# A change to a kernel

A Trainium2 kernel in raw Bass. Each change is traced through the code before it is run; then its result is given, and at the end why.

## The inputs

From the reference program:

~~~python
kernel_name = 'mk_lm_tower_d1_tok_ids1024_r4_835627'
~~~

The reference program's inputs, by name, type and shape:

~~~text
x: int32 [4, 512]
L0_tok_weight: float32 [256, 50257]
L0_tok_bias: float32 [256]
L0_attn_Wq: float32 [256, 128]
L0_attn_Wk: float32 [256, 128]
L0_attn_Wv: float32 [256, 256]
L0_attn_Wgk1: float32 [256, 16]
L0_attn_Wgk2: float32 [16, 128]
L0_attn_bgk2: float32 [128]
L0_attn_Wg: float32 [256, 256]
L0_attn_gnw: float32 [16]
L0_attn_Wo: float32 [256, 256]
L0_ffn_wq: float32 [256, 256]
L0_ffn_wk: float32 [256, 256]
L0_ffn_wv: float32 [256, 256]
L0_ffn_wo: float32 [256, 256]
L0_ffn_w_router: float32 [256, 8]
L0_ffn_wg: float32 [8, 256, 704]
L0_ffn_wu: float32 [8, 256, 704]
L0_ffn_wd: float32 [8, 704, 256]
L0_ffn_g1: float32 [256]
L0_ffn_g2: float32 [256]
~~~

## The kernel

This version passes the check below. Parts that the changes do not touch are left out, as marked.

~~~python
from contextlib import ExitStack
import numpy as np
import concourse.bass as bass
from concourse import mybir
ALU = mybir.AluOpType
ACT = mybir.ActivationFunctionType
AX = mybir.AxisListType
F32 = mybir.dt.float32
F16 = mybir.dt.float16
I32 = mybir.dt.int32
P = 128
B, T, D = 4, 512, 256
KC = D // P
TT = T // P
NT = B * TT
H = 16
DK, DV = 8, 16
# ... lines 18 to 21 left out
UH, U = 8, B * H // 8
VW = UH * (HD + 1) + 32 - (HD + 1)
ST = 64
X, HID, TOP = 8, 704, 2
HC = [(c * P, min(P, HID - c * P)) for c in range(-(-HID // P))]
XT = (NT * P * TOP + X * (P - 1)) // P
# ... lines 28 to 32 left out
def shape_constants():
# ... lines 34 to 42 left out
    rows = H * DK
    e_reset = np.ones((X, NT), np.float32)
    e_reset[:, 0] = 0
    f = lambda a: np.ascontiguousarray(a, np.float32)
    parts = [
# ... lines 48 to 53 left out
        ("rank8", f(np.broadcast_to(X - np.arange(X), (P, X)))),
        ("ereset", f(np.broadcast_to(e_reset.reshape(-1), (P, X * NT)))),
        ("xreset", f(np.broadcast_to(np.float32([0] + [1] * (X - 1)), (P, X)))),
# ... lines 57 to 62 left out
    first = [
        ("subreset", f(np.broadcast_to(gate, (P, T)))),
        ("headblock", f(np.arange(rows)[:, None] // DK == np.arange(H * DV)[None, :] // DV)),
        ("headmean", f((heads[:, None] == heads[None, :]) / DV)),
        ("headmask", f((np.arange(rows)[:, None] // DK) % HPG == np.arange(HPG)[None, :])),
    ]
    half = [
        ("ident16", np.eye(P)),
        ("future_k", np.where(i[None, :] > i[:, None], NEVER, 0)),
# ... lines 72 to 75 left out
    at, where = 0, {}
# ... lines 77 to 84 left out
        self.tensor, self.words, self.at = tensor, words, 0
# ... lines 86 to 113 left out
    def __init__(self, eng, sem, base=0):
        self.eng, self.sem, self.base, self.n = eng, sem, base, 0
# ... lines 116 to 119 left out
def linear_attention(nc, ctx, s):
# ... lines 121 to 135 left out
    ks = ar.take(TT, P)
# ... lines 137 to 148 left out
    ps, c = s.psum, s.const
# ... lines 150 to 154 left out
    sem = {n: ctx.enter_context(nc.semaphore("gla_" + n)) for n in names}
# ... lines 156 to 223 left out
    def _(eng):
# ... lines 225 to 232 left out
        def project(bank, w, n, name):
            for k in range(KC):
                m = eng.matmul(ps[0:n, bank, :], w[:, k, :], xT[:, k, :], start=k == 0, stop=k == KC - 1)
# ... lines 236 to 256 left out
        def chunks(b):
            eng.wait_ge(sem["v"], (b + 1) * TT)
            eng.wait_ge(sem["kst"], b + 1)
            for t in range(TT):
                m = eng.transpose(ps[:, 0, t * P:(t + 1) * P], ks[:, t, :], c("ident"))
# ... lines 262 to 266 left out
            def scores(t):
                for i, k in enumerate((ka, kb)):
# ... lines 269 to 278 left out
            for t in range(TT):
# ... lines 280 to 284 left out
                cols = slice(t * P, (t + 1) * P)
                for g in range(G):
                    eng.wait_ge(sem["att"], b * TT * G + t * G + g + 1)
                    for j in (0, 2, 1, 3):
                        pair = (g * HPG + j) // 2
                        rows = slice(32 * (pair % 4), 32 * (pair % 4) + 32)
                        m = eng.matmul(ps[rows, 4 + pair // 4, cols],
                                       vz[:, t, pair, 2 * (j % 2):2 * (j % 2) + 2, :].rearrange("p a d -> p (a d)"),
                                       att[:, g, j, :], start=j % 2 == 0, stop=True, skip_group_check=True)
                    m.then_inc(sem["used"], 1)
                if t:
                    eng.wait_ge(sem["sadd"], b * (TT - 1) + t)
                    for k in range(KC):
                        m = eng.matmul(ps[:, 4 + k, cols], state[:, t % 2, k * P:(k + 1) * P], qi[:, t, :],
                                       start=False, stop=True, skip_group_check=True)
# ... lines 300 to 327 left out
    def _(eng):
# ... lines 329 to 359 left out
        def queries_and_keys(b):
# ... lines 361 to 375 left out
            lo, hi = slice(0, SUB), slice(SUB, P)
# ... lines 377 to 381 left out
            o.after(eng.tensor_tensor(ks[:, :, hi], kp[:, :, hi], eo[:, :, hi], ALU.mult))
            eng.tensor_tensor(ks[:, :, lo], kb[:, :, lo], ei[:, :, P - 1:P].broadcast_to([P, TT, SUB]),
# ... lines 384 to 389 left out
            m.then_inc(sem["qx"], 1)
            o.after(eng.tensor_copy(qi[:, :, lo], qd[:, :, lo]))
            o.after(eng.tensor_tensor(qi[:, :, hi], qd[:, :, hi], ei[:, :, SUB - 1:SUB].broadcast_to([P, TT, SUB]),
                                      ALU.mult))
            o.after(eng.tensor_tensor(dec.unsqueeze(2), ei[:, :, SUB - 1:SUB], ei[:, :, P - 1:P], ALU.mult))
        def gate(b):
            for k in range(KC):
                eng.wait_ge(sem["th"], b * KC + k + 1)
                eng.scalar_tensor_tensor(sg[:, k, :], th, 1.0, ps[:, 6 + k, :], ALU.add, ALU.mult)\
                   .then_inc(sem["sg"], 1)
                eng.wait_ge(sem["sg"], b * KC + k + 1)
        def chunks(b):
            for t in range(TT):
                for g in range(G):
                    n = t * G + g
                    eng.wait_ge(sem["ap"], b * TT * G + n + 1)
                    if t:
                        eng.wait_ge(sem["used"], b * TT * G + n - G + 1)
                    eng.tensor_tensor(att[:, g, :, :], ps[:, g, :].rearrange("p (j n) -> p j n", j=HPG),
                                      spread(c("upto"), 1, HPG), ALU.mult).then_inc(sem["att"], 1)
                    if g == 1 and t < TT - 1:
                        eng.wait_ge(sem["sp"], b * (TT - 1) + t + 1)
                        own = dstate if t else state[:, 1, :]
                        m = eng.tensor_tensor(own, ps[:, 7, 0:D], c("headblock"), ALU.mult)
                        if t:
                            o.after(m)
                            m = eng.scalar_tensor_tensor(state[:, (t + 1) % 2, :], state[:, t % 2, :],
                                                         dec[:, t:t + 1], dstate, ALU.mult, ALU.add)
                        m.then_inc(sem["sadd"], 1)
                        eng.wait_ge(sem["sadd"], b * (TT - 1) + t + 1)
                if b + 1 < B and t == 1:
                    moments(b + 1)
                if b + 1 < B and t == 2:
                    layernorm(b + 1)
        def normalise(b):
            for k in range(KC):
                eng.wait_ge(sem["rinv"], b * KC + k + 1)
                o.after(eng.scalar_tensor_tensor(ogT[:, k, :], oT(k), s.gnw_half, ogT[:, k, :], ALU.mult, ALU.mult))
                eng.tensor_tensor(ogT[:, k, :], ogT[:, k, :], sg[:, k, :], ALU.mult).then_inc(sem["og"], 1)
        def add_outputs(b):
            for i in range(2):
                eng.wait_ge(sem["yp"], b * 2 + i + 1)
                hh = s.h[:, b * TT + 2 * i:b * TT + 2 * i + 2, :]
                eng.tensor_tensor(hh, hh, ps[:, 4 + i, :].rearrange("p (t d) -> p t d", t=2),
                                  ALU.add).then_inc(sem["h"], 1)
        moments(0)
        layernorm(0)
        gate_bias(0)
        for b in range(B):
            queries_and_keys(b)
            gate(b)
            if b:
                add_outputs(b - 1)
            chunks(b)
            if b + 1 < B:
                gate_bias(b + 1)
            normalise(b)
        add_outputs(B - 1)
def softmax_attention(nc, ctx, s):
    ar = Arena(s.scratch, s.scratch_words)
    x = ar.take(TT, D)
    heads = ar.take(TT, D)
    n1T = ar.take(KC, T)
    oT = ar.take(KC, T)
    nT = oT
    qk = ar.take(2, 2 * UH * HD)
    rot = ar.take(2 * UH * HD)
    sq = ar.take(TT, UH, ST, dtype=F16)
    sk = ar.take(TT, UH, ST, dtype=F16)
    qT = ar.take(2, UH // 2, T, dtype=F16)
    kT = ar.take(2, UH // 2, T, dtype=F16)
    va = ar.take(2, TT, VW)
    vh = va[:, :, :, 0:UH * (HD + 1)].rearrange("p u t (h d) -> p u t h d", h=UH)
    pT = ar.take(2, 10 * P)
    oq = ar.take(T)
    mx = ar.take(TT, UH)
    rden = ar.take(TT, 4)
    stats, mv, rn = ar.take(TT, 6), ar.take(B, TT, 2), ar.take(B, 2, TT)
    ssq, r2 = ar.take(TT), ar.take(TT)
    junk = ar.take(D)
    stage = ar.take(2, HID)
# ... lines 471 to 476 stand in the diff
             "n2", "nTp", "nT", "lp", "lg", "split", "w0", "w1", "dve", "act", "pool"]
    sem = {n: ctx.enter_context(nc.semaphore("att_" + n)) for n in names}
    block = ctx.enter_context(nc.Block())
    has_next = lambda u: u + 1 < U
    new_sequence = lambda u: u >= 0 and u % 2 == 0 and u // 2 + 1 < B
    closing = lambda u: u >= 2 and u % 2 == 0
    routing_turn = lambda u: u >= 3 and u % 2
    @block.gpsimd
    def _(eng):
        o = Order(eng, sem["pool"])
        def split(n):
            eng.wait_ge(sem[f"w{n % 2}"], 16 * (n // 2 + 1))
            w, w16 = stage[:, n % 2, :], (s.wg, s.wu)[n % 2]
            o.after(eng.tensor_scalar(w, w, W_SCALE, None, ALU.mult))
            o.after(eng.tensor_copy(w16[:, n // 2, 0, :], w))
            eng.tensor_tensor(w16[:, n // 2, 1, :], w, w16[:, n // 2, 0, :], ALU.subtract).then_inc(sem["split"], 1)
        def norm_factors(b):
            eng.wait_ge(sem["mv"], b + 1)
            eng.tensor_scalar(rn[:, b, 0, :], mv[:, b, :, 1], 1e-5, None, ALU.add).then_inc(sem["pool"], 1)
            eng.tensor_scalar(rn[:, b, 1, :], mv[:, b, :, 1], 1.0 + 1e-6, 1e-11, ALU.mult, ALU.add)\
               .then_inc(sem["pool"], 1)
            o.n += 2
            eng.wait_ge(sem["pool"], o.n)
            r = rn[:, b].rearrange("p a t -> p (a t)")
            eng.tensor_tensor(r, r, c("powers")[:, 0:2 * TT], ALU.pow).then_inc(sem["rn"], 1)
        def rms_factors(b):
            eng.wait_ge(sem["ssq"], (b + 1) * TT)
            o.after(eng.tensor_scalar(r2, ssq, 1.0 / D, 1e-6, ALU.mult, ALU.add))
            eng.tensor_tensor(r2, r2, c("powers")[:, 0:TT], ALU.pow).then_inc(sem["r2"], 1)
        chunks = iter(range(2 * X * KC))
        def splits(n):
            for _ in range(n):
                split(next(chunks))
        norm_factors(0)
        for u in range(-1, U):
            splits(1 if u in (-1, U - 1) else 2)
            if new_sequence(u):
                norm_factors(u // 2 + 1)
            splits(1 if u in (-1, U - 1) else 2)
            if closing(u):
                rms_factors(u // 2 - 1)
        rms_factors(B - 1)
    @block.sync
    def _(eng):
        def store_tokens(b):
            eng.wait_ge(sem["n2"], (b + 1) * TT)
            eng.dma_start(s.tokens[b * TT * P:(b + 1) * TT * P, :].rearrange("(t p) d -> p t d", p=P),
                          s.n2[:, b * TT:(b + 1) * TT, :]).then_inc(s.tokens_out, 16)
        for n in range(2 * X * KC):
            if n >= 2:
                eng.wait_ge(sem["split"], n - 1)
            eng.dma_start(stage[:, n % 2, :], s.wgu_dram[n % 2][n // 2]).then_inc(sem[f"w{n % 2}"], 16)
            if n in (18, 26):
                store_tokens((n - 18) // 8)
        store_tokens(2)
        for b in range(3):
            eng.wait_ge(s.tokens_out, 16 * (b + 1))
            eng.wait_ge(sem["nTp"], (b + 1) * KC)
            for n in (2 * b, 2 * b + 1):
                s.load_down(eng, n)
        store_tokens(3)
    @block.scalar
    def _(eng):
        o = Order(eng, sem["act"])
        def n1_out(b, k):
            eng.wait_ge(sem["n1Tp"], b * KC + k + 1)
            eng.activation(n1T[:, k, :], ps[:, STK, :], ACT.Copy).then_inc(sem["n1T"], 1)
        def v_and_high(u, t):
            n = u * TT + t
            eng.wait_ge(sem["qkr"], n + 1)
            if u >= 2:
                eng.wait_ge(sem["pv"], (u - 1) * UH)
            hv = lambda a: a.rearrange("p (h d) -> p h d", d=HD)
            eng.activation(vh[:, u % 2, t, :, 0:HD], hv(ps[:, MAXB + t % 2, 2 * UH * HD:3 * UH * HD]), ACT.Copy)\
               .then_inc(sem["va"], 1)
            eng.wait_ge(sem["rope"], n + 1)
            if u:
                eng.wait_ge(sem["s2Tp"], u * 2)
            two = lambda a: a.rearrange("p h (j d) -> p h j d", d=HD)
            q, k = hv(qk[:, t % 2, 0:UH * HD]), hv(qk[:, t % 2, UH * HD:2 * UH * HD])
# ... lines 557 to 560 left out
        def stacks_out(u, t):
            eng.wait_ge(sem["sTp"], u * TT + t + 1)
            both = ps[:, STK, :].bitcast(F16).rearrange("p (s a n) -> p s a n", s=2, n=P)
            for i, dst in enumerate((qT, kT)):
                eng.activation(dst[:, u % 2, :, t * P:(t + 1) * P], both[:, i], ACT.Copy).then_inc(sem["stT"], 1)
        def shifted_q_out(u, ts):
            for t in ts:
                eng.wait_ge(sem["s2Tp"], u * 2 + t // 2 + 1)
                two = ps[:, (TAIL, STK)[t // 2], :].bitcast(F16).rearrange("p (s a n) -> p s a n", s=2, n=P)
                eng.activation(qT[:, u % 2, :, t * P:(t + 1) * P], two[:, t % 2], ACT.Copy).then_inc(sem["q2T"], 1)
        def exponentials(u, h):
            n = u * UH + h
# ... lines 573 to 584 left out
            if name == "oT" and b:
                eng.wait_ge(sem["lp"], b)
            if name == "nT":
                eng.wait_ge(sem["yp"], (b + 1) * 2)
            eng.activation(oT[:, k, :], ps[:, TAIL, :], ACT.Copy).then_inc(sem[name], 1)
        def squares(b):
            eng.wait_ge(sem["g"], (b + 1) * 2)
            for t in range(TT):
                eng.activation(junk, x[:, t, :], ACT.Square, accum_out=ssq[:, t:t + 1]).then_inc(sem["ssq"], 1)
                eng.wait_ge(sem["ssq"], b * TT + t + 1)
        def turn(u):
            def step(h):
                if u >= 0:
                    exponentials(u, h)
            step(0)
            if u >= 1:
                quad_out(2 * u - 1)
            step(1)
            if has_next(u):
                v_and_high(u + 1, 0)
                v_and_high(u + 1, 1)
            step(2)
            if has_next(u):
                stacks_out(u + 1, 0)
            if closing(u):
                tail_out("oT", u // 2 - 1, 0)
            step(3)
            if has_next(u):
                stacks_out(u + 1, 1)
            if closing(u):
                tail_out("oT", u // 2 - 1, 1)
            if routing_turn(u):
                tail_out("nT", (u - 3) // 2, 0)
            step(4)
            if u >= 0:
                quad_out(2 * u)
            if routing_turn(u):
                tail_out("nT", (u - 3) // 2, 1)
            if has_next(u):
                v_and_high(u + 1, 2)
                v_and_high(u + 1, 3)
            step(5)
            if has_next(u):
                stacks_out(u + 1, 2)
            step(6)
            if has_next(u):
                stacks_out(u + 1, 3)
            step(7)
            if new_sequence(u):
                n1_out(u // 2 + 1, 0)
            if closing(u):
                squares(u // 2 - 1)
            if new_sequence(u):
                n1_out(u // 2 + 1, 1)
            if has_next(u):
                shifted_q_out(u + 1, range(TT))
        for k in range(KC):
            n1_out(0, k)
        for u in range(-1, U):
            turn(u)
        quad_out(2 * U - 1)
        for k in range(KC):
            tail_out("oT", B - 1, k)
        squares(B - 1)
        for k in range(KC):
            tail_out("nT", B - 1, k)
    @block.tensor
    def _(eng):
        eng.wait_ge(s.att_w_in, s.att_w_n - 1)
        def n1_up(b, k):
            eng.wait_ge(sem["n1"], (b + 1) * TT)
            if k:
                eng.wait_ge(sem["n1T"], b * KC + k)
            elif b:
                eng.wait_ge(sem["stT"], 2 * (2 * b) * TT)
            for t in range(TT):
                m = eng.transpose(ps[:, STK, t * P:(t + 1) * P], s.n2[:, b * TT + t, k * P:(k + 1) * P], c("ident"))
            m.then_inc(sem["n1Tp"], 1)
        def project(u, t):
            n = u * TT + t
# ... lines 665 to 671 stand in the diff
            for k in range(KC):
                m = eng.matmul(ps[:, MAXB + t % 2, 0:3 * UH * HD], n1T[:, k, t * P:(t + 1) * P],
                               w[:, k, :, u % 2, :], start=k == 0, stop=k == KC - 1)
            m.then_inc(sem["pj"], 1)
        def stack_up(u, t):
            n = u * TT + t
            eng.wait_ge(sem["stk"], n + 1)
            if t:
                eng.wait_ge(sem["stT"], 2 * n)
            for i, stack in enumerate((sq, sk)):
                for a in range(UH // 2):
                    at_word = (i * UH // 2 + a) * P // 2
                    m = eng.transpose(ps[:, STK, at_word:at_word + P // 2].bitcast(F16),
                                      stack[:, t, 2 * a:2 * a + 2, :].rearrange("p h d -> p (h d)"), s.ident16)
            m.then_inc(sem["sTp"], 1)
# ... lines 687 to 702 stand in the diff
                if t == 0:
                    eng.wait_ge(sem["stT"], 2 * (u + 1) * TT)
                    eng.wait_ge(sem["n1T"], min((u + 1) // 2 + 1, B) * KC)
                for a in range(UH // 2):
                    at_word = (t % 2 * UH // 2 + a) * P // 2
                    m = eng.transpose(ps[:, (TAIL, STK)[t // 2], at_word:at_word + P // 2].bitcast(F16),
                                      sq[:, t, 2 * a:2 * a + 2, :].rearrange("p h d -> p (h d)"), s.ident16)
                if t % 2:
                    m.then_inc(sem["s2Tp"], 1)
        def scores(u, h):
            n = u * UH + h
            rows = slice((h % 2) * ST, (h % 2 + 1) * ST)
            if n:
                eng.wait_ge(sem["exp"], n)
            spot = lambda kt, w: ps[:, at[kt] // 4, at[kt] % 4 * P:(at[kt] % 4 + w) * P]
            for kt in range(TT):
                eng.matmul(spot(kt, TT - kt), kT[rows, u % 2, h // 2, kt * P:(kt + 1) * P],
                           qT[rows, u % 2, h // 2, kt * P:T], start=kt != 3, stop=True, skip_group_check=True)
            for kt in range(TT):
                m = eng.matmul(spot(kt, 1), s.ident16, s.future_q, start=False, stop=True, skip_group_check=True)
            m.then_inc(sem["pp"], 1)
        def weighted_values(u, h):
            n, j = u * UH + h, h % 4
            eng.wait_ge(sem["exp"], n + 1)
            if j == 0 and n:
                eng.wait_ge(sem["oq"], n // 4)
            for kt in range(TT):
                m = eng.matmul(ps[32 * j:32 * j + 32, OUT, kt * P:T],
                               va[:, u % 2, kt, h * (HD + 1):h * (HD + 1) + 32],
                               pT[:, n % 2, at[kt] * P:(at[kt] + TT - kt) * P],
                               start=kt == 0, stop=True, skip_group_check=True)
            m.then_inc(sem["pv"], 1)
        def queries_back(quad):
            eng.wait_ge(sem["oq"], quad + 1)
            if quad:
                eng.wait_ge(sem["on"], quad)
            for t in range(TT):
                m = eng.transpose(ps[:, TAIL, t * P:(t + 1) * P], oq[:, t * P:(t + 1) * P], c("ident"))
            m.then_inc(sem["oqTp"], 1)
        def heads_up(b, k):
            eng.wait_ge(sem["on"], 4 * (b + 1))
            if k:
                eng.wait_ge(sem["oT"], b * KC + k)
            for t in range(TT):
                m = eng.transpose(ps[:, TAIL, t * P:(t + 1) * P], heads[:, t, k * P:(k + 1) * P], c("ident"))
            m.then_inc(sem["oTp"], 1)
        def output_projection(b, i):
            eng.wait_ge(sem["oT"], (b + 1) * KC)
            for t in (2 * i, 2 * i + 1):
                for k in range(KC):
                    m = eng.matmul(ps[:, TAIL, (t % 2) * D:(t % 2 + 1) * D], oT[:, k, t * P:(t + 1) * P],
                                   s.wo[:, k, :], start=k == 0, stop=k == KC - 1)
            m.then_inc(sem["yp"], 1)
        def n2_up(b, k):
            eng.wait_ge(sem["n2"], (b + 1) * TT)
            if k:
                eng.wait_ge(sem["nT"], b * KC + k)
            for t in range(TT):
                m = eng.transpose(ps[:, TAIL, t * P:(t + 1) * P], s.n2[:, b * TT + t, k * P:(k + 1) * P], c("ident"))
            m.then_inc(sem["nTp"], 1)
        def router(b):
            eng.wait_ge(sem["nT"], (b + 1) * KC)
            for t in range(TT):
                for k in range(KC):
                    m = eng.matmul(ps[:, TAIL, t * X:(t + 1) * X], nT[:, k, t * P:(t + 1) * P], s.wr[:, k, :],
                                   start=k == 0, stop=k == KC - 1)
            m.then_inc(sem["lp"], 1)
        def turn(u):
            last = (u - 3) // 2
            def step(h):
                if u >= 0:
                    if h < UH - 1:
                        scores(u, h + 1)
                    weighted_values(u, h)
            if has_next(u):
                project(u + 1, 0)
            if u >= 0:
                eng.wait_ge(sem["q2T"], (u + 1) * TT)
                scores(u, 0)
            if has_next(u):
                project(u + 1, 1)
            step(0)
            if u >= 1:
                queries_back(2 * u - 1)
            step(1)
            if closing(u):
                heads_up(u // 2 - 1, 0)
            if has_next(u):
                stack_up(u + 1, 0)
                project(u + 1, 2)
                project(u + 1, 3)
            step(2)
            if closing(u):
                heads_up(u // 2 - 1, 1)
            if routing_turn(u):
                eng.wait_ge(sem["on"], 2 * u)
                n2_up(last, 0)
            if has_next(u):
                stack_up(u + 1, 1)
            step(3)
            if closing(u):
                output_projection(u // 2 - 1, 0)
            if routing_turn(u):
                n2_up(last, 1)
            if has_next(u):
                max_scores(u + 1, 0, HALVES[0])
            step(4)
            if has_next(u):
                max_scores(u + 1, 0, HALVES[1])
            if u >= 0:
                if closing(u):
                    eng.wait_ge(sem["g"], (u // 2 - 1) * 2 + 1)
                if routing_turn(u):
                    eng.wait_ge(sem["nT"], (last + 1) * KC)
                queries_back(2 * u)
            if has_next(u):
                stack_up(u + 1, 2)
                max_scores(u + 1, 1, HALVES[0])
            step(5)
            if has_next(u):
                max_scores(u + 1, 1, HALVES[1])
            if closing(u):
                eng.wait_ge(sem["on"], 2 * u + 1)
                output_projection(u // 2 - 1, 1)
            if routing_turn(u):
                eng.wait_ge(sem["on"], 2 * u + 1)
                router(last)
            if has_next(u):
                stack_up(u + 1, 3)
                max_scores(u + 1, 2, HALVES[0])
            step(6)
            if new_sequence(u):
                n1_up(u // 2 + 1, 0)
            if has_next(u):
                max_scores(u + 1, 2, HALVES[1])
            step(7)
            if has_next(u):
                max_scores(u + 1, 3, HALVES[0])
            if new_sequence(u):
                n1_up(u // 2 + 1, 1)
            if has_next(u):
                if u >= 0:
                    eng.wait_ge(sem["on"], 2 * u + 1)
                if closing(u):
                    eng.wait_ge(sem["g"], (u // 2) * 2)
                if routing_turn(u):
                    eng.wait_ge(sem["lg"], last + 1)
                shifted_q(u + 1, (0, 1))
                max_scores(u + 1, 3, HALVES[1])
                shifted_q(u + 1, (2, 3))
        for k in range(KC):
            n1_up(0, k)
        eng.wait_ge(s.att_w_in, s.att_w_n)
        for u in range(-1, U):
            turn(u)
        eng.wait_ge(sem["lg"], B - 1)
        queries_back(2 * U - 1)
        for k in range(KC):
            heads_up(B - 1, k)
        for i in range(2):
            if i:
                eng.wait_ge(sem["g"], (B - 1) * 2 + 1)
            output_projection(B - 1, i)
        eng.wait_ge(sem["g"], B * 2)
        for k in range(KC):
            n2_up(B - 1, k)
        router(B - 1)
    @block.vector
    def _(eng):
        eng.wait_ge(s.att_w_in, s.att_w_n - 1)
        o = Order(eng, sem["dve"])
        v3 = lambda a: a.rearrange("p (h d) -> p h d", d=HD)
        half = HD // 2
        def moments(b):
            for t in range(TT):
                eng.bn_stats(stats[:, t, :], s.h[:, b * TT + t, :]).then_inc(sem["dve"], 1)
            o.n += TT
            eng.wait_ge(sem["dve"], o.n)
            for t in range(TT):
                m = eng.bn_aggr(mv[:, b, t, :], stats[:, t, :])
                if t < TT - 1:
                    m.then_inc(sem["dve"], 1)
            o.n += TT - 1
            m.then_inc(sem["mv"], 1)
            eng.wait_ge(sem["mv"], b + 1)
            eng.wait_ge(sem["dve"], o.n)
        def normalised(b, factor, out, done):
            for t in range(TT):
                eng.tensor_scalar(out[:, t, :], s.h[:, b * TT + t, :], mv[:, b, t, 0:1], rn[:, b, factor, t:t + 1],
                                  ALU.subtract, ALU.mult).then_inc(sem[done], 1)
        def rmsnormed(b):
            eng.wait_ge(sem["rn"], b + 1)
            normalised(b, 1, s.n2[:, b * TT:(b + 1) * TT, :], "n1")
        def rotate(u, t):
            n = u * TT + t
            eng.wait_ge(sem["pj"], n + 1)
            if n >= 2:
                eng.wait_ge(sem["hi"], 2 * (n - 1))
            qkp = v3(ps[:, MAXB + t % 2, 0:2 * UH * HD])
            cos, sin = (c(name)[:, t * HD:(t + 1) * HD] for name in ("cos", "sin"))
            o.after(eng.tensor_tensor(v3(qk[:, t % 2]), qkp, spread(cos, 1, 2 * UH), ALU.mult))
            o.after(eng.tensor_tensor(v3(rot)[:, :, 0:half], qkp[:, :, half:HD], spread(sin[:, 0:half], 1, 2 * UH),
                                      ALU.mult))
            eng.tensor_tensor(v3(rot)[:, :, half:HD], qkp[:, :, 0:half], spread(sin[:, half:HD], 1, 2 * UH),
                              ALU.mult).then_inc(sem["qkr"], 1)
            eng.wait_ge(sem["qkr"], n + 1)
            eng.tensor_tensor(qk[:, t % 2], qk[:, t % 2], rot, ALU.add).then_inc(sem["rope"], 1)
            eng.wait_ge(sem["rope"], n + 1)
        def low_halves(u, t):
            n = u * TT + t
            eng.wait_ge(sem["hi"], 2 * n + 2)
            o.after(eng.memset(sq[:, t, :, 3 * HD:3 * HD + 1], 0.0))
            o.after(eng.scalar_tensor_tensor(sq[:, t, :, 2 * HD:3 * HD], v3(qk[:, t % 2, 0:UH * HD]), HD ** -0.5,
                                             sq[:, t, :, 0:HD], ALU.mult, ALU.subtract))
            eng.tensor_tensor(sk[:, t, :, HD:2 * HD], v3(qk[:, t % 2, UH * HD:2 * UH * HD]), sk[:, t, :, 0:HD],
# ... lines 918 to 928 stand in the diff
                eng.tensor_scalar(sq[:, t, :, 3 * HD:3 * HD + 1], mx[:, t, :].unsqueeze(2), -1.0, None, ALU.mult)\
                   .then_inc(sem["neg"], 1)
                eng.wait_ge(sem["neg"], u * TT + t + 1)
        def divided(quad):
            eng.wait_ge(sem["oqTp"], quad + 1)
            out = ps[:, TAIL, :].rearrange("p (t h d) -> p t h d", t=TT, h=4)
            o.after(eng.reciprocal(rden.unsqueeze(3), out[:, :, :, HD:HD + 1]))
            if quad >= 4:
                eng.wait_ge(sem["oTp"], quad // 4 * KC)
            q = quad % 4
            hq = heads[:, :, q * 4 * HD:(q + 1) * 4 * HD].rearrange("p t (h d) -> p t h d", h=4)
            eng.tensor_tensor(hq, out[:, :, :, 0:HD], spread(rden, 3, HD), ALU.mult).then_inc(sem["on"], 1)
            eng.wait_ge(sem["on"], quad + 1)
        def layernormed(b):
            eng.wait_ge(sem["ssq"], b * TT)
            normalised(b, 0, x, "x")
        def add_attention(b, i):
            eng.wait_ge(sem["yp"], b * 2 + i + 1)
            eng.wait_ge(sem["x"], (b + 1) * TT)
            x2 = x[:, 2 * i:2 * i + 2, :]
            eng.tensor_tensor(x2, x2, ps[:, TAIL, :].rearrange("p (t d) -> p t d", t=2), ALU.add)\
               .then_inc(sem["g"], 1)
            eng.wait_ge(sem["g"], b * 2 + i + 1)
        def n2_and_h(b):
            hb = s.h[:, b * TT:(b + 1) * TT, :]
            o.after(eng.tensor_tensor(hb, hb, x, ALU.add))
            eng.wait_ge(sem["r2"], b + 1)
            for t in range(TT):
                eng.scalar_tensor_tensor(s.n2[:, b * TT + t, :], x[:, t, :], r2[:, t:t + 1], s.g2,
                                         ALU.mult, ALU.mult).then_inc(sem["n2"], 1)
            eng.wait_ge(sem["n2"], (b + 1) * TT)
        def logits(b):
            eng.wait_ge(sem["lp"], b + 1)
            eng.tensor_copy(s.logits[:, b * TT:(b + 1) * TT, :],
                            ps[:, TAIL, 0:TT * X].rearrange("p (t x) -> p t x", t=TT)).then_inc(sem["lg"], 1)
        def turn(u):
            if has_next(u):
                rotate(u + 1, 0)
                rotate(u + 1, 1)
            if u >= 1:
                divided(2 * u - 1)
            if has_next(u):
                low_halves(u + 1, 0)
                low_halves(u + 1, 1)
            if routing_turn(u):
                n2_and_h((u - 3) // 2)
            if new_sequence(u):
                moments(u // 2 + 1)
            if has_next(u):
                rotate(u + 1, 2)
                rotate(u + 1, 3)
            if closing(u):
                layernormed(u // 2 - 1)
            if closing(u):
                add_attention(u // 2 - 1, 0)
            if has_next(u):
                maxima(u + 1, 0, HALVES[0])
                low_halves(u + 1, 2)
                low_halves(u + 1, 3)
                maxima(u + 1, 0, HALVES[1])
            if new_sequence(u):
                rmsnormed(u // 2 + 1)
            if has_next(u):
                maxima(u + 1, 1, HALVES[0])
            if u >= 0:
                divided(2 * u)
            if has_next(u):
                maxima(u + 1, 1, HALVES[1])
                maxima(u + 1, 2, HALVES[0])
            if closing(u):
                add_attention(u // 2 - 1, 1)
            if has_next(u):
                maxima(u + 1, 2, HALVES[1])
                maxima(u + 1, 3, HALVES[0])
            if routing_turn(u):
                logits((u - 3) // 2)
            if has_next(u):
                maxima(u + 1, 3, HALVES[1])
        moments(0)
        rmsnormed(0)
        for k in range(KC):
            m = eng.tensor_scalar(s.wqkv[:, k, :], s.wqkv[:, k, :], s.g1[:, k:k + 1], None, ALU.mult)
            if k < KC - 1:
                o.after(m)
        m.then_inc(s.att_w_in, 1)
        o.after(eng.memset(sq[:, :, :, 3 * HD:ST], 0.0))
        o.after(eng.memset(sk[:, :, :, 3 * HD:ST], 0.0))
        o.after(eng.memset(sk[:, :, :, 3 * HD:3 * HD + 1], 1.0))
        for u in range(2):
            o.after(eng.memset(va[:, u, :, UH * (HD + 1):VW], 0.0))
            o.after(eng.memset(vh[:, u, :, :, HD:HD + 1], 1.0))
        for u in range(-1, U):
            turn(u)
        divided(2 * U - 1)
        layernormed(B - 1)
        for i in range(2):
            add_attention(B - 1, i)
        n2_and_h(B - 1)
        logits(B - 1)
def routing(nc, ctx, s):
    ar = Arena(s.scratch, s.scratch_words)
    ar.at = s.wd_words
    tx = lambda: ar.take(NT, X)
    eq, one1, one2, lg2, both, pref, tot = (tx() for _ in range(7))
    m1, m2, pick, w1s, w2s = (ar.take(NT) for _ in range(5))
    incl, excl, tot_e = ar.take(X, NT), ar.take(X, NT), ar.take(X, NT)
    n_t, end_t = ar.take(X), ar.take(X)
    free = Arena(s.wqkv[:, :, :].rearrange("p k n -> p (k n)"), KC * 3 * D)
    slot, col, row = ar.take(TOP, NT), ar.take(TOP, NT), ar.take(TOP, NT)
    slot_i, col_i = (ar.take(TOP * NT).bitcast(I32).rearrange("p (i t) -> p i t", i=TOP) for _ in range(2))
    in_row = ar.take(TOP * NT, P, dtype=F16)
    in_tile = free.take(TOP * NT, XT, dtype=F16)
    cmp_t, own = free.take(XT, X), free.take(XT)
    token1, second, spare = (free.take(XT) for _ in range(3))
    tiles_i = ar.tensor[:, ar.at:ar.at + X].bitcast(I32)
    ps, c = s.psum, s.const
    names = ["both", "cnt", "in", "src", "e", "we", "dve", "pad", "scaled", "hi", "lo_dve", "lo_pool"]
    sem = {n: ctx.enter_context(nc.semaphore("route_" + n)) for n in names}
    block = ctx.enter_context(nc.Block())
    @block.vector
    def _(eng):
        o = Order(eng, sem["dve"])
        eng.wait_ge(s.tokens_out, 16 * 3)
        for n in range(DQ - 1, STAGES, DQ):
            eng.memset(s.stage[HC[-1][1]:P, n, DC - 1, :], 0.0).then_inc(sem["pad"], 1)
        thirds = iter(range(DQ - 1, X * DQ, DQ))
        def low_parts(k):
            for _ in range(k):
                n = next(thirds)
                eng.wait_ge(sem["hi"], n + 1)
                eng.scalar_tensor_tensor(s.wd[:, n * DC:(n + 1) * DC, 1, :], s.stage[:, n % STAGES], W_SCALE,
                                         s.wd[:, n * DC:(n + 1) * DC, 0, :], ALU.mult, ALU.subtract)\
                   .then_inc(sem["lo_dve"], 1)
        def first_of_the_largest(values, top, onehot):
            o.after(eng.tensor_reduce(top, values, AX.X, ALU.max))
            o.after(eng.tensor_tensor(eq, values, spread(top, 2, X), ALU.is_equal))
            o.after(eng.tensor_tensor(eq, eq, spread(c("rank8"), 1, NT), ALU.mult))
            o.after(eng.tensor_reduce(pick, eq, AX.X, ALU.max))
            o.after(eng.tensor_tensor(onehot, eq, spread(pick, 2, X), ALU.is_equal))
        lg = s.logits[:, :, :]
        first_of_the_largest(lg, m1, one1)
        o.after(eng.scalar_tensor_tensor(lg2, one1, -3e38, lg, ALU.mult, ALU.add))
        first_of_the_largest(lg2, m2, one2)
        eng.tensor_tensor(both, one1, one2, ALU.add).then_inc(sem["both"], 1)
        eng.tensor_tensor(w2s, m2, m1, ALU.subtract).then_inc(sem["e"], 1)
        low_parts(2)
        eng.wait_ge(sem["we"], 1)
        o.after(eng.tensor_scalar(w1s, w2s, 1.0, None, ALU.add))
        o.after(eng.reciprocal(s.w[:, 0, :], w1s))
        o.after(eng.tensor_tensor(s.w[:, 1, :], w2s, s.w[:, 0, :], ALU.mult))
        eng.wait_ge(sem["cnt"], 1)
        o.after(eng.tensor_copy(pref, ps[:, 0, 0:NT * X].rearrange("p (t e) -> p t e", e=X)))
        o.after(eng.tensor_copy(tot_e, ps[:, 1, 0:NT * X].rearrange("p (t e) -> p e t", e=X)))
        o.after(eng.tensor_tensor_scan(incl.rearrange("p e t -> p (e t)"), c("ereset"),
                                       tot_e.rearrange("p e t -> p (e t)"), 0.0, ALU.mult, ALU.add))
        o.after(eng.tensor_tensor(excl, incl, tot_e, ALU.subtract))
        o.after(eng.tensor_scalar(tiles_i, incl[:, :, NT - 1], P - 1.0, None, ALU.add))
        o.after(eng.tensor_scalar(tiles_i, tiles_i, 7, None, ALU.arith_shift_right))
        o.after(eng.tensor_copy(n_t, tiles_i))
        low_parts(1)
        o.after(eng.tensor_tensor_scan(end_t, c("ones")[:, 0:X], n_t, 0.0, ALU.mult, ALU.add))
        o.after(eng.tensor_tensor(cmp_t, spread(end_t, 1, XT), spread(c("count")[:, 0:XT], 2, X), ALU.is_le))
        o.after(eng.tensor_reduce(own, cmp_t, AX.X, ALU.add))
        o.after(eng.tensor_scalar(s.expert[:, :], own, X - 1.0, None, ALU.min))
# ... lines 1093 to 1097 left out
        for i, onehot in enumerate((one1, one2)):
            o.after(eng.tensor_tensor(lg2, onehot, pref, ALU.mult))
            o.after(eng.tensor_reduce(slot[:, i, :], lg2, AX.X, ALU.add))
# ... lines 1101 to 1107 left out
        for i in range(TOP):
            part = slice(i * NT, (i + 1) * NT)
# ... lines 1110 to 1124 left out
        low_parts(X - 6)
    @block.scalar
    def _(eng):
# ... lines 1128 to 1142 left out
        high_parts(range(4, X * DQ))
    @block.gpsimd
    def _(eng):
        for n in range(X * DQ):
# ... lines 1147 to 1151 left out
    def _(eng):
        eng.wait_ge(sem["both"], 1)
        rhs = both.rearrange("p t e -> p (t e)")
        eng.matmul(ps[:, 0, 0:NT * X], c("before"), rhs, start=True, stop=True)
        eng.matmul(ps[:, 1, 0:NT * X], c("ones"), rhs, start=True, stop=True).then_inc(sem["cnt"], 1)
# ... lines 1157 to 1163 left out
    def _(eng):
        for n in range(STAGES, X * DQ):
# ... lines 1166 to 1171 left out
def experts(nc, ctx, s):
    ar = Arena(s.scratch, s.scratch_words)
    ar.at = s.wd_words
# ... lines 1175 to 1181 left out
    ps, c = s.psum, s.const
    names = ["x0", "x1", "xTp", "xTh", "xT", "gp", "sil", "hid", "hTp", "hTh", "lo4", "hT", "yp", "y", "out0", "out1"]
    sem = {n: ctx.enter_context(nc.semaphore("exp_" + n)) for n in names}
# ... lines 1185 to 1215 left out
    def _(eng):
# ... lines 1217 to 1221 left out
        def down(j, e, first=False):
# ... lines 1223 to 1226 left out
            for q, (_, size) in enumerate(HC):
# ... lines 1228 to 1233 left out
        def expert(j):
            return eng.value_load(s.expert[0:1, bass.ds(j, 1)], min_val=0, max_val=X - 1)
        def tile(j, r, nth, first=False, last=False):
# ... lines 1237 to 1240 left out
            for u in range(2):
                if not first:
                    eng.wait_ge(sem["hid"], 2 * j - 1 + u)
                for which, w in enumerate((s.wg, s.wu)):
# ... lines 1245 to 1257 left out
            for q, (h0, n) in enumerate(HC):
# ... lines 1259 to 1347 left out
def build(nc, a, out):
    s = Shared()
    with ExitStack() as ctx:
        sb = lambda name, shape, dt=F32: ctx.enter_context(nc.sbuf_tensor(name, shape, dt))
        sem = lambda name: ctx.enter_context(nc.semaphore(name))
        s.psum = ctx.enter_context(nc.psum_tensor("psum", [P, 8, 512], F32))
# ... lines 1354 to 1372 left out
        s.wg, s.wu = (sb(n, [P, X * KC, 2, HID], F16) for n in ("w_gate", "w_up"))
        s.wd_words = X * len(HC) * D
# ... lines 1375 to 1399 left out
        s.logits = sb("logits", [P, NT, X])
        s.wqkv, s.wo, s.wr = w3("wqkv", 3 * D), w3("wo", D), w3("wr", X)
        s.g1_t = sb("g1", [P, KC]); s.g1 = s.g1_t[:, :]
        s.g2_t = sb("g2", [P, D]); s.g2 = s.g2_t[:, :]
        s.ident16, s.future_k, s.future_q = (tables[n] for n in ("ident16", "future_k", "future_q"))
# ... lines 1405 to 1412 left out
        def load_attention_weights(eng):
            for i, name in enumerate(("wq", "wk", "wv")):
# ... lines 1415 to 1484 left out
~~~

## The check

Each version is built for the chip and then run in the instruction-level simulator with its race detector on. The run must end, and the outputs must be finite and agree with the reference within bounds. A version can fail by a data race, a semaphore race, a deadlock, NaN or inf, wrong values, a read of memory that it has not written, or a refusal by the build. The simulator fills memory that was never written with NaN and refuses most reads of bytes that still belong to an earlier tile.

## Change 1, to the kernel above

~~~diff
--- before.py
+++ after.py
@@ -471,6 +471,9 @@
     ps, c = s.psum, s.const
     OUT, TAIL, MAXB, STK = 3, 4, 5, 7
     HALVES = range(UH // 2), range(UH // 2, UH)
+    SHARE = [min(UH // 2, TT // (t + 1)) for t in range(TT)]
+    FILLED = [sum(UH // n for n in SHARE[:t]) for t in range(TT + 1)]
+    filling = lambda u, t, h: u * FILLED[TT] + FILLED[t] + h // SHARE[t]
     at = {0: 0, 1: 4, 3: 7, 2: 8}
     names = ["mv", "rn", "n1", "n1Tp", "n1T", "pj", "va", "qkr", "rope", "hi", "stk", "sTp", "stT", "mp", "mx",
              "neg", "s2Tp", "q2T", "pp", "exp", "pv", "oq", "oqTp", "on", "oTp", "oT", "yp", "x", "g", "ssq", "r2",
@@ -665,7 +668,7 @@
             if t == 0:
                 eng.wait_ge(sem["n1T"], (u // 2 + 1) * KC)
                 if u:
-                    eng.wait_ge(sem["mx"], u * TT * UH)
+                    eng.wait_ge(sem["mx"], filling(u, 0, 0))
             if t >= 2:
                 eng.wait_ge(sem["va"], n - 1)
             w = s.wqkv.rearrange("p k (j g n) -> p k j g n", j=3, g=2)
@@ -687,16 +690,18 @@
         def max_scores(u, t, hs):
             eng.wait_ge(sem["stT"], 2 * (u * TT + t + 1))
             for h in hs:
-                n = (u * TT + t) * UH + h
-                if t == 0 and h < 2:
+                n, i = filling(u, t, h), h % SHARE[t]
+                if t == 0 and h == 0:
                     eng.wait_ge(sem["va"], (u + 1) * TT)
-                else:
+                elif i == 0 and n - 1 > filling(u, 0, 0):
                     eng.wait_ge(sem["mx"], n - 1)
-                rows, bank = slice(h % 2 * ST, (h % 2 + 1) * ST), MAXB + n % 2
-                eng.matmul(ps[:, bank, 0:(t + 1) * P], qT[rows, u % 2, h // 2, t * P:(t + 1) * P],
-                           kT[rows, u % 2, h // 2, 0:(t + 1) * P], start=True, stop=True)
-                eng.matmul(ps[:, bank, t * P:(t + 1) * P], s.ident16, s.future_k,
-                           start=False, stop=True, skip_group_check=True).then_inc(sem["mp"], 1)
+                rows, bank, width = slice(h % 2 * ST, (h % 2 + 1) * ST), MAXB + n % 2, (t + 1) * P
+                eng.matmul(ps[:, bank, i * width:(i + 1) * width], qT[rows, u % 2, h // 2, t * P:(t + 1) * P],
+                           kT[rows, u % 2, h // 2, 0:width], start=True, stop=True, skip_group_check=True)
+                m = eng.matmul(ps[:, bank, i * width + t * P:(i + 1) * width], s.ident16, s.future_k,
+                               start=False, stop=True, skip_group_check=True)
+                if i == SHARE[t] - 1:
+                    m.then_inc(sem["mp"], 1)
         def shifted_q(u, ts):
             for t in ts:
                 eng.wait_ge(sem["neg"], u * TT + t + 1)
@@ -918,11 +923,11 @@
                               ALU.subtract).then_inc(sem["stk"], 1)
             eng.wait_ge(sem["stk"], n + 1)
         def maxima(u, t, hs):
-            for h in hs:
-                n = (u * TT + t) * UH + h
+            for h in hs[::SHARE[t]]:
+                n, share = filling(u, t, h), SHARE[t]
                 eng.wait_ge(sem["mp"], n + 1)
-                eng.tensor_reduce(mx[:, t, h:h + 1], ps[:, MAXB + n % 2, 0:(t + 1) * P], AX.X, ALU.max)\
-                   .then_inc(sem["mx"], 1)
+                of_heads = ps[:, MAXB + n % 2, 0:share * (t + 1) * P].rearrange("p (h n) -> p h n", h=share)
+                eng.tensor_reduce(mx[:, t, h:h + share], of_heads, AX.X, ALU.max).then_inc(sem["mx"], 1)
             if hs[-1] == UH - 1:
                 eng.wait_ge(sem["mx"], n + 1)
                 eng.wait_ge(sem["sTp"], u * TT + t + 1)
~~~

### Trace

1. The diff, in its order.
 - Setup: `SHARE`, `FILLED` and `filling` number the PSUM fills.
 - `project`: the `mx` threshold changes from `u * TT * UH` to `filling(u, 0, 0)`.
 - `max_scores`: several heads go side by side into bank `MAXB + n % 2`, with new `mx` waits and one `mp` increment per fill.
 - `maxima`: one `tensor_reduce` per fill into `mx[:, t, h:h + share]`, with one `mx` increment.

2. Constants. UH=8 and TT=4, so `min(UH // 2, TT // (t + 1))` gives SHARE = [4, 2, 1, 1]. `UH // n` gives 2, 4, 8, 8, so FILLED = [0, 2, 6, 14, 22]. The fills of unit u are 22u+0,1 for t=0, 22u+2..5 for t=1, 22u+6..13 for t=2 and 22u+14..21 for t=3. Share times width is 4·128, 2·256, 1·384 and 1·512 columns, so no fill passes the 512 fp32 words of a bank. A slice such as `i * width + t * P:(i + 1) * width` is always 128 columns, the width of `future_k`. The names exist before any closure calls them.

3. Does a half ever cut a fill in two? HALVES are range(0,4) and range(4,8). For t=0, h=0..3 gives `h // 4` = 0 and h=4..7 gives 1. For t=1, halves hold fills 2,3 and 4,5. `hs[::SHARE[t]]` gives [0] or [4], then [0,2] or [4,6], then every head. Producer and consumer name the same fills in the same order.

4. Do the counts agree? `if i == SHARE[t] - 1: m.then_inc(sem["mp"], 1)` fires at h=3 and 7 for t=0, at odd h for t=1 and at every h afterwards: 2+4+8+8 = 22 per unit. Fill n leaves `mp` at n+1, and `eng.wait_ge(sem["mp"], n + 1)` asks exactly that. The increment hangs on the final mask matmul of the fill; the Trainium skill's TensorE page states that matmuls start and complete in program order, so the earlier heads of that fill have landed too. `mx` likewise gains 22 per unit.

5. Is a bank rewritten before its reader is done? Fill n uses bank 5 + n%2, last used by fill n-2. `eng.wait_ge(sem["mx"], n - 1)` means fills up to n-2 were reduced.
 - u=0, n=2 (t=1, h=0): waits mx ≥ 1, fill 0 read.
 - n=6 (t=2, h=0): waits mx ≥ 5, fill 4 read.
 - n=21: waits mx ≥ 20, fill 19 read.
 - Heads with i>0 do not wait, but they continue a fill whose i=0 head already did, and DVE cannot read it before `mp`.

6. The gap is n = 22u+1 (t=0, h=4): `n - 1 > filling(u, 0, 0)` is 22u > 22u, false, so no wait is issued. Who used bank 6 before? `project(u, 1)` and `project(u, 3)`. Their readers are `rotate` on DVE and the v copy on ACT. The h=0 call waited `va` ≥ (u+1)·TT, and ACT increments `va` for each t only after `qkr`, whose increment sits on DVE's last PSUM read. Both banks are therefore free. Reads from the previous unit were closed by `project(u, 0)` waiting mx ≥ 22u, the total of all earlier units: for u=1, 22; for u=7, 154. `project(u, 1)` follows it on the same queue. The suspicion closes.

7. Does a later head's `start=True` damage an earlier head's partial sum in the same bank? By the skill's PSUM page, `first_mm` clears bits over the whole bank but leaves data. Order for t=0: head 0 scores (start), head 0 mask (adds, bits set by the scores matmul), head 1 scores (clears all bits, writes columns 128..255), head 1 mask adds to columns 128..255. Each head's two matmuls are adjacent, so no group is open when the next start comes. Cleared heads keep finished data and nothing accumulates on them again. `output_projection` also places two started groups in one TAIL bank and reads both. Fine.

8. Row tiles. Formerly n%2 equalled h%2, so bank 5 saw scores matmuls only from rows 0..63 and bank 6 only from rows 64..127. Now heads 0 and 1 put matmuls from different row halves into one bank. The PSUM page warns that two different row tiles writing one bank × quadrant can collide. Between them stands the mask matmul with `s.ident16`, which contracts all 128 rows and shares array rows with both neighbours, so the two half-array matmuls are not adjacent. The skill does not say explicitly how a full-row matmul separates them; a small residual risk remains, on silicon more than in the check.

9. Can the fewer, larger steps deadlock? PE order in a turn: scores t=0 H0, H1, then t=1 H0, and so on; DVE: maxima t=0 H0, low halves 2 and 3, maxima t=0 H1, later t=1 H0. The t=1 H0 fills wait mx ≥ 22u+1 and 22u+2, meaning both t=0 halves reduced. The old code, at head 3 of t=1, waited on `mx` for ten heads, a point past both t=0 halves and into t=1 H0. For t=1 H1, fills 4 and 5 wait 3 and 4, meaning t=1 H0 reduced; the old waits reached further. Fills of t=2 and t=3 wait on the fill two back, the same distance as before. No wait demands later DVE work than formerly, and DVE's `mp` waits still ask only for the half PE has issued.

10. `maxima` operands. `of_heads` is [128, share, (t+1)·128] in one PSUM bank, reduced along X into `mx[:, t, h:h + share]`, [128, share] fp32 in SBUF. A single PSUM input is legal for VectorE; `first_of_the_largest` reduces the same rank. After the loop n is the last fill, and `eng.wait_ge(sem["mx"], n + 1)` covers all eight columns before the negation reads `mx[:, t, :]`. The next unit overwrites them only after DVE waited `neg`.

11. Other waits on `mx`: the printed lines show only `project`, `max_scores` and `maxima`, all renumbered. Omitted ACT lines in `exponentials` are not shown. `shifted_q` follows on `neg`, whose per-t count is unchanged. qT is overwritten only after `s2Tp`, which trails the relevant score matmuls on PE.

12. Weighing: counts, widths, mask positions and bank reuse all agree. The riskiest new access is fill 22u+1 entering bank 6 without an `mx` wait; `eng.wait_ge(sem["va"], (u + 1) * TT)` at h=0 with `project`'s mx ≥ 22u closes it. A pass is forecast, with residual doubt over the mixed row tiles in one bank.

Verdict before the run: it passes the check (chance of passing: 90 in 100).

### Result

The version failed with a data race.

~~~text
PsumBankConflict: PSUM bank conflict (core 0): PE WRITE(psum) and the earlier PE WRITE(psum) both use PSUM bank 5, partitions 0-31, and nothing orders them: the earlier instruction is PE instruction #617 and engine PE is only synchronized with PE instructions through #616. PSUM collision: two Tensor Engine matmuls from different row tiles (stationary operands at SBUF partitions 0 and 64, tiling mode 64x128) write the same PSUM bank quadrant (partitions 0-127 and 0-127) without ordering. The PE array runs different row tiles of one tiling mode concurrently; on trn2 this is NRT error 1004 (PSUM_COLLISION) at 4 or more fp32 columns per matmul and silently wrong sums at 1-2 columns.
Prior Instruction I-2773 :  PE Matmult wait:S[att_va]>=4 out=[dt.float32@psum_set+2560:[[4096, 128], [1, 128]]] in=[dt.float16@scratch_set+17920:[[35072, 64], [1, 128]], dt.float16@scratch_set+13824:[[35072, 64], [1, 128]]] start_tensor_calc=True stop_tensor_calc=True tile_size=(64, 128) tile_position=(0, 0) 
Current Instruction I-2775 :  PE Matmult out=[dt.float32@psum_set+2688:[[4096, 128], [1, 128]]] in=[dt.float16@scratch_set+2262528:[[35072, 64], [1, 128]], dt.float16@scratch_set+2258432:[[35072, 64], [1, 128]]] start_tensor_calc=True stop_tensor_calc=True tile_size=(64, 128) tile_position=(64, 0) 
~~~

## Trying a fix

Step 8 of the trace found this fault. I-2773, tile_position (0, 0) at psum_set+2560, is head 0's scores matmul; I-2775, tile_position (64, 0) at psum_set+2688, is head 1's, both in PSUM bank 5. Each fill must hold heads of one row half.

~~~diff
--- before.py
+++ after.py
@@ -696,7 +696,8 @@
                 elif i == 0 and n - 1 > filling(u, 0, 0):
                     eng.wait_ge(sem["mx"], n - 1)
-                rows, bank, width = slice(h % 2 * ST, (h % 2 + 1) * ST), MAXB + n % 2, (t + 1) * P
-                eng.matmul(ps[:, bank, i * width:(i + 1) * width], qT[rows, u % 2, h // 2, t * P:(t + 1) * P],
-                           kT[rows, u % 2, h // 2, 0:width], start=True, stop=True, skip_group_check=True)
+                parity, pair = h // (UH // 2), h % (UH // 2)
+                rows, bank, width = slice(parity * ST, (parity + 1) * ST), MAXB + n % 2, (t + 1) * P
+                eng.matmul(ps[:, bank, i * width:(i + 1) * width], qT[rows, u % 2, pair, t * P:(t + 1) * P],
+                           kT[rows, u % 2, pair, 0:width], start=True, stop=True, skip_group_check=True)
                 m = eng.matmul(ps[:, bank, i * width + t * P:(i + 1) * width], s.ident16, s.future_k,
                                start=False, stop=True, skip_group_check=True)
@@ -928,5 +929,8 @@
                 eng.wait_ge(sem["mp"], n + 1)
                 of_heads = ps[:, MAXB + n % 2, 0:share * (t + 1) * P].rearrange("p (h n) -> p h n", h=share)
-                eng.tensor_reduce(mx[:, t, h:h + share], of_heads, AX.X, ALU.max).then_inc(sem["mx"], 1)
+                parity, pair = h // (UH // 2), h % (UH // 2)
+                by_pair = mx[:, t, :].rearrange("p (a j) -> p a j", j=2)
+                eng.tensor_reduce(by_pair[:, pair:pair + share, parity], of_heads, AX.X, ALU.max)\
+                   .then_inc(sem["mx"], 1)
             if hs[-1] == UH - 1:
                 eng.wait_ge(sem["mx"], n + 1)
~~~

Positions 0 to 3 become heads 0, 2, 4, 6 and positions 4 to 7 become heads 1, 3, 5, 7, so no fill mixes row halves. When a bank changes halves, an mx wait or project's wait orders the fills. Counts and widths stay the same. The strided output of tensor_reduce puts each maximum back in its head's column. The remaining risks are that output pattern and a fault hidden behind the first. Chance of passing: 90 in 100.

The patched version passed the check.

The pass confirms that the regrouped fills clear the reported conflict and that the outputs with the strided `mx` write agree with the reference. It does not by itself prove each column of `mx`, since a shift of a head's scores largely cancels in the softmax; that `by_pair` puts each maximum in its head's column follows from the code. It was not run on a chip. The patch cures the fault and keeps the batching; it gives up the alternation of row halves from head to head. "Each fill must hold heads of one row half" is too strong: a wait between the differing halves would also supply the order. No other printed place needs mending.

## Why change 1 failed

The rule stands in the message and in the Trainium skill's PSUM page: different row tiles of one tiling mode may not write one bank × quadrant without synchronization. Before the change `n % 2` equalled `h % 2`, so each bank met scores matmuls from one row half only.

On a chip, adjacent matmuls of this kind collide (error 1004). Whether the intervening full-row matmul keeps these two apart there was not run.

The trace in hindsight. Step 8 went wrong. It found the exact place, "heads 0 and 1 put matmuls from different row halves into one bank", and then let it go because the mask matmul on all 128 rows stands between, "so the two half-array matmuls are not adjacent". That a full-row matmul separates two row tiles was assumed; the step itself left the point open. The PSUM page leaves synchronization between row tiles to software, and the changed code had no wait between heads with i = 0 and i = 1: `elif i == 0 and n - 1 > filling(u, 0, 0)` excludes every later head of a fill. Placing the residual risk "on silicon more than in the check" was also wrong, since the check reports exactly this pair.

Step 12 named fill 22u+1 as the riskiest new access; the access that failed was the second head of fill 0. The counts of steps 2 to 4 hold, and the patched version keeps them.

To carry over. When a change packs several row-tiled matmuls into one PSUM bank, list the row tile of each write per bank and quadrant and look for a wait between differing tiles of one tiling mode; do not accept an intervening full-row matmul as that ordering.
